# A change to a kernel

A Trainium2 kernel in raw Bass. Each change is traced through the code before it is run; then its result is given, and at the end why.

## The inputs

From the reference program:

~~~python
kernel_name = 'mk_conv_seq_d4_conv_nhwc384_r4_611aa4'
~~~

The reference program's inputs, by name, type and shape:

~~~text
x: float32 [4, 32, 32, 96]
L0_conv_sin: float32 [32, 32, 8]
L0_conv_cos: float32 [32, 32, 8]
L0_conv_mask: float32 [12, 1024, 1024]
L0_conv_pos_w: float32 [3, 3, 1, 96]
L0_conv_pos_b: float32 [96]
L0_conv_ln1_g: float32 [96]
L0_conv_ln1_b: float32 [96]
L0_conv_q_w: float32 [96, 96]
L0_conv_q_b: float32 [96]
L0_conv_k_w: float32 [96, 96]
L0_conv_k_b: float32 [96]
L0_conv_v_w: float32 [96, 96]
L0_conv_v_b: float32 [96]
L0_conv_lepe_w: float32 [5, 5, 1, 96]
L0_conv_lepe_b: float32 [96]
L0_conv_out_w: float32 [96, 96]
L0_conv_out_b: float32 [96]
L0_conv_ln2_g: float32 [96]
L0_conv_ln2_b: float32 [96]
L0_conv_fc1_w: float32 [96, 384]
L0_conv_fc1_b: float32 [384]
L0_conv_fc2_w: float32 [384, 96]
L0_conv_fc2_b: float32 [96]
L0_conv_dw_w: float32 [3, 3, 1, 384]
L0_conv_dw_b: float32 [384]
L1_conv_ln_g: float32 [96]
L1_conv_ln_b: float32 [96]
L1_conv_w_in: float32 [384, 96]
L1_conv_w_out: float32 [96, 192]
L1_conv_f_wih_fw: float32 [288, 192]
L1_conv_f_whh_fw: float32 [288, 96]
L1_conv_f_bih_fw: float32 [288]
L1_conv_f_bhh_fw: float32 [288]
L1_conv_f_wih_rv: float32 [288, 192]
L1_conv_f_whh_rv: float32 [288, 96]
L1_conv_f_bih_rv: float32 [288]
L1_conv_f_bhh_rv: float32 [288]
L1_conv_b_wih_fw: float32 [288, 192]
L1_conv_b_whh_fw: float32 [288, 96]
L1_conv_b_bih_fw: float32 [288]
L1_conv_b_bhh_fw: float32 [288]
L1_conv_b_wih_rv: float32 [288, 192]
L1_conv_b_whh_rv: float32 [288, 96]
L1_conv_b_bih_rv: float32 [288]
L1_conv_b_bhh_rv: float32 [288]
L2_conv_n1_g: float32 [96]
L2_conv_n1_b: float32 [96]
L2_conv_w_in: float32 [96, 192]
L2_conv_b_in: float32 [192]
L2_conv_k_conv: float32 [3, 3, 1, 192]
L2_conv_on_g: float32 [192]
L2_conv_on_b: float32 [192]
L2_conv_w_out: float32 [192, 96]
L2_conv_b_out: float32 [96]
L2_conv_n2_g: float32 [96]
L2_conv_n2_b: float32 [96]
L2_conv_w1: float32 [96, 384]
L2_conv_b1: float32 [384]
L2_conv_w2: float32 [384, 96]
L2_conv_b2: float32 [96]
L3_conv_n1_g: float32 [96]
L3_conv_n1_b: float32 [96]
L3_conv_w_in: float32 [96, 192]
L3_conv_b_in: float32 [192]
L3_conv_k_conv: float32 [3, 3, 1, 192]
L3_conv_on_g: float32 [192]
L3_conv_on_b: float32 [192]
L3_conv_w_out: float32 [192, 96]
L3_conv_b_out: float32 [96]
L3_conv_n2_g: float32 [96]
L3_conv_n2_b: float32 [96]
L3_conv_w1: float32 [96, 384]
L3_conv_b1: float32 [384]
L3_conv_w2: float32 [384, 96]
L3_conv_b2: float32 [96]
~~~

## The kernel

This version passes the check below. Parts that the changes do not touch are left out, as marked.

~~~python
import concourse.bass as bass
from concourse import mybir
from concourse.alu_op_type import AluOpType as ALU
from contextlib import ExitStack, contextmanager
F = mybir.dt.float32
BF = mybir.dt.bfloat16
H16 = mybir.dt.float16
ACT = mybir.ActivationFunctionType
AX = mybir.AxisListType
NB = 4
HH = 32
L = HH * HH
# ... lines 13 to 57 left out
def border(padded, width):
    _, _, rows, columns = padded.shape
    inner = slice(width, rows - width)
    return [padded[:, :, 0:width, :], padded[:, :, rows - width:rows, :],
            padded[:, :, inner, 0:width], padded[:, :, inner, columns - width:columns]]
# ... lines 63 to 246 left out
ND = 4
SCANS = ('f_fw', 'b_rv', 'f_rv', 'b_fw')
NG = 3
T = 16
NC = L // T
# ... lines 252 to 278 left out
def gru_weights(nc, ctx, wih_d, whh_d):
# ... lines 280 to 283 left out
    wi = sb("wi", [C + 2, 2, 3, ND * NG, 128], BF)
    wp = sb("wp", [C + 1, 2, ND * NG, 128], H16)
    unscale = sb("unscale", [C, 2])
    with ExitStack() as c:
# ... lines 288 to 295 left out
        clear(nc, "g", [wi[:, :, :, :, C:128], wp[:, :, :, C:128]])
# ... lines 297 to 336 left out
                                 ALU.add).then_inc(step, 1)
                ve.tensor_scalar(unscale[:, 0:1], power[0:C, :].bitcast(F), 2.0 ** -14, None, ALU.mult)
                ve.tensor_scalar(unscale[:, 1:2], power[0:C, :].bitcast(F), -2.0 ** -14, None,
                                 ALU.mult).then_inc(step, 1)
                ve.wait_ge(step, 5)
                by = scale[:, :].bitcast(F)
                ve.tensor_scalar(negated[:, :], by, -1.0, None, ALU.mult).then_inc(step, 1)
                ve.wait_ge(step, 7)
                of_gate = lambda t: t.rearrange("p (d g) c -> p d g c", g=NG)
                keep_way, update = of_gate(whole), of_gate(whole)[:, :, 1, :]
                ve.tensor_scalar(keep_way[:, :, 0, :], keep_way[:, :, 0, :], by[0:C + 1], None, ALU.mult)
                ve.tensor_scalar(keep_way[:, :, 2, :], keep_way[:, :, 2, :], by[0:C + 1], None, ALU.mult)
                ve.tensor_scalar(update, update, negated[0:C + 1, :], None, ALU.mult).then_inc(step, 1)
                for k in range(2):
                    gates = of_gate(wih[k][:, :, :])
                    for g, factor in ((0, by), (1, negated[:, :]), (2, by)):
                        ve.tensor_scalar(gates[:, :, g, :], gates[:, :, g, :], factor[0:K[k]], None, ALU.mult)
                ve.wait_ge(high, 1)
                ve.tensor_tensor(wp[:, 1, :, 0:C], whole, wp[:, 0, :, 0:C], ALU.subtract)
        split_bf16(nc, "g_wi", [(wih[k][:, :, :], rests[k][:, :, :], [wi[0:K[k], k, p, :, 0:C] for p in range(3)])
                                for k in range(2)])
    return wi, wp, unscale
def gru_phase(nc, inner, Y, wi, wp, unscale):
    with ExitStack() as c:
        def sb(n, s, d=F): return c.enter_context(nc.sbuf_tensor("g_" + n, s, d))
        def sem(n): return c.enter_context(semaphore(nc, "g_" + n))
        hp = [sb(f"hp{u}", [97, GC, 2], H16) for u in range(2)]
        gates = [sb(f"gates{u}", [C, GC, 6]) for u in range(2)]
        tn = [sb(f"tn{u}", [C, GC, 3]) for u in range(2)]
        e1 = [sb(f"e1{u}", [C, GC, 2]) for u in range(2)]
        hs = [sb(f"hs{u}", [C, 2, GC, 2]) for u in range(2)]
        zr_bank = {(u, k): c.enter_context(nc.psum_tensor(f"g_zr{u}{k}", [128, 2, 2, NB, 2 * T], F))
                   for u in range(2) for k in range(2)}
        n_bank = {(u, k): c.enter_context(nc.psum_tensor(f"g_n{u}{k}", [128, 4, 2 * NB, T], F))
                  for u in range(2) for k in range(2)}
        init, seen = sem("init"), sem("seen")
        pair = lambda n: [sem(f"{n}{u}") for u in range(2)]
        h1_ok, h2_ok, zr_mm, n_and_gates, pre, n_and_zh, h_ok, y_ok = map(
            pair, ("h1", "h2", "zr_mm", "n_and_gates", "pre", "n_and_zh", "h", "y"))
        block = c.enter_context(nc.Block())
        flat = lambda t: t.rearrange("p c e -> p (c e)")
        n_terms = {uk: t[:, 0:3].rearrange("p a c t -> p (a c) t").rearrange("p (c e) t -> p c e t", e=3)
                   for uk, t in n_bank.items()}
        column = lambda u, t: t if u == 0 else T - 1 - t
        def projections(pe, chunk, k, items):
            for d, g, half, i in items:
                u, K, (px, pw) = d // 2, (96, 98)[half], PRODUCTS[i]
                at = T + chunk * T if u == 0 else L - chunk * T
                o = n_terms[u, k][:, (d % 2) * NB:(d % 2 + 1) * NB, 2, :] if g == 2 else \
                    zr_bank[u, k][:, 1 - g, d % 2, :, 0:T]
                x = inner[0:K, half, px, :, bass.ds(at, T)]
                first = d % 2 == 0 and half == 0 and g != 1 and i == 0
                pe.matmul(o, wi[0:K, half, pw, d * NG + g, :], x, start=first, stop=False, skip_group_check=True)
        items = [(d, g, half, i) for d in range(ND) for g in range(NG) for half in range(2)
                 for i in range(len(PRODUCTS))]
        @block.tensor
        def _(pe):
            pe.wait_ge(init, 4)
            projections(pe, 0, 0, items)
            with pe.Fori(0, NC // UNROLL) as i:
                for kk in range(UNROLL):
                    k = kk % 2
                    for t in range(T):
                        s = (i * UNROLL + kk) * T + t
                        for u in range(2):
                            at = column(u, t)
                            for e, ok, parts in ((1, h1_ok, 2), (0, h2_ok, 1)):
                                pe.wait_ge(ok[u], s + 1)
                                for g in range(2):
                                    for d in range(2):
                                        for part in range(parts):
                                            mm = pe.matmul(zr_bank[u, k][:, 1 - g, d, :, at],
                                                           wp[0:97, part, (2 * u + d) * NG + g, :],
                                                           hp[u][0:97, d * NB:(d + 1) * NB, e], start=False,
                                                           stop=(e == 0), skip_group_check=True)
                            mm.then_inc(zr_mm[u], 1)
                            for d in range(2):
                                for part in range(2):
                                    mm = pe.matmul(n_terms[u, k][:, d * NB:(d + 1) * NB, 0:2, at],
                                                   wp[0:97, part, (2 * u + d) * NG + 2, :],
# ... lines 417 to 422 stand in the diff
        @block.vector
        def _(ve):
            for u in range(2):
                ve.memset(gates[u][:, :, :], 0.0).then_inc(init, 1)
                ve.wait_ge(init, 2 * u + 1)
                ve.memset(gates[u][:, :, 2:3], 1.0)
                ve.memset(hp[u][0:96, :, :], 0.0)
                ve.memset(hp[u][96:97, :, 1], 1.0)
                ve.memset(hp[u][96:97, :, 0], 0.0)
                ve.memset(hs[u][:, :, :, :], 0.0).then_inc(init, 1)
            ve.wait_ge(init, 4)
            for u in range(2):
                ve.sem_inc(h1_ok[u], 1)
                ve.sem_inc(h2_ok[u], 1)
                ve.sem_inc(y_ok[u], 1)
            def before_n(u, k, t, s):
                ve.wait_ge(n_and_gates[u], 2 * s + 2)
                ve.tensor_tensor_scan(flat(tn[u][:, :, :]), flat(gates[u][:, :, 0:6:2]),
                                      flat(n_terms[u, k][0:C, :, :, column(u, t)]),
                                      0.0, ALU.mult, ALU.add).then_inc(pre[u], 1)
            def z_times_h(u, t, s):
                ve.wait_ge(y_ok[u], s + 1)
                ve.scalar_tensor_tensor(e1[u][:, :, 1], gates[u][:, :, 3], -1.0, hs[u][:, 1 - t % 2, :, 1],
                                        ALU.add, ALU.mult).then_inc(n_and_zh[u], 1)
            def new_h(u, t, s):
                ve.wait_ge(n_and_zh[u], 2 * s + 2)
                keep = flat(gates[u][:, :, 0:6:3])
                ve.tensor_tensor_scan(flat(hp[u][0:C]), keep, flat(e1[u][:, :, :]), 0.0, ALU.mult,
                                      ALU.subtract).then_inc(h1_ok[u], 1)
                ve.tensor_tensor_scan(flat(hs[u][:, t % 2]), keep, flat(e1[u][:, :, :]), 0.0, ALU.mult,
                                      ALU.subtract).then_inc(h_ok[u], 1)
            def low_part(u, t, s):
                ve.wait_ge(h_ok[u], s + 1)
                ve.tensor_tensor(hp[u][0:C, :, 0], hs[u][:, t % 2, :, 1], hp[u][0:C, :, 1],
                                 ALU.subtract).then_inc(h2_ok[u], 1)
            with ve.Fori(0, NC // UNROLL) as i:
                for kk in range(UNROLL):
                    k = kk % 2
                    for t in range(T):
                        s = (i * UNROLL + kk) * T + t
                        before_n(0, k, t, s)
                        z_times_h(0, t, s)
                        new_h(0, t, s)
                        before_n(1, k, t, s)
                        low_part(0, t, s)
                        z_times_h(1, t, s)
                        new_h(1, t, s)
                        low_part(1, t, s)
        @block.scalar
        def _(act):
            to_gate, to_tanh = act.alloc_register("g_to_gate"), act.alloc_register("g_to_tanh")
            act.reg_load(to_gate, unscale[0:1, 0:1].bitcast(mybir.dt.int32))
            act.reg_load(to_tanh, unscale[0:1, 1:2].bitcast(mybir.dt.int32))
            act.preload_act_table(ACT.Sigmoid)
            with act.Fori(0, NC // UNROLL) as i:
                for kk in range(UNROLL):
                    k = kk % 2
                    for t in range(T):
                        s = (i * UNROLL + kk) * T + t
                        for u in range(2):
                            zr = zr_bank[u, k][0:C, :, :, :, column(u, t)].rearrange("p g d b -> p g (d b)")
                            act.wait_ge(zr_mm[u], s + 1)
                            act.activation(gates[u][:, :, 3:5].rearrange("p c g -> p g c"), zr, ACT.Sigmoid,
                                           scale=to_gate).then_inc(n_and_gates[u], 1)
                            act.wait_ge(pre[u], s + 1)
                            act.activation(e1[u][:, :, 0], tn[u][:, :, 2], ACT.Tanh,
                                           scale=to_tanh).then_inc(n_and_zh[u], 1)
        @block.gpsimd
        def _(po):
            yv = Y[:, :, :].rearrange("p d (b t) -> p d b t", b=NB)
            with po.Fori(0, NC // UNROLL) as i:
                for kk in range(UNROLL):
                    k = kk % 2
                    for t in range(T):
                        s = (i * UNROLL + kk) * T + t
                        for u in range(2):
                            po.wait_ge(h_ok[u], s + 1)
                            if u:
                                po.sem_inc(seen, 1)
                            h = hs[u][:, t % 2, :, 1].rearrange("p (d b) -> p d b", d=2)
                            token = s if u == 0 else L - 1 - s
                            po.tensor_copy(yv[:, 2 * u:2 * u + 2, :, bass.ds(token, 1)],
                                           h.unsqueeze(3)).then_inc(y_ok[u], 1)
# ... lines 506 to 842 left out
def retention_block(nc, d, x, v, vector_pairs, mean96, eps6, q_rows, k_rows, o_parts):
    with ExitStack() as outer:
# ... lines 845 to 851 left out
        with ExitStack() as ctx:
# ... lines 853 to 865 left out
            with nc.sbuf_tensor("r_xpad", [C, NB, HH + 2, HH + 2], F) as xpad:
# ... lines 867 to 1049 left out
def gru_block(nc, d, x, v, mean96, eps5):
    with ExitStack() as outer:
        z = outer.enter_context(nc.sbuf_tensor("s_z", [C, 2, N], F))
        with ExitStack() as mid:
            y = mid.enter_context(nc.sbuf_tensor("s_y", [C, ND, N], F))
            with ExitStack() as ctx:
                wi, wp, unscale = gru_weights(nc, ctx, d["L1_wih"], d["L1_whh"])
                inner = ctx.enter_context(nc.sbuf_tensor("s_inner", [C + 2, 2, 3, NB, L + 2 * T], BF))
                with ExitStack() as c2:
# ... lines 1059 to 1061 left out
                    with semaphore(nc, "s_cleared") as cleared, nc.Block() as block:
                        @block.gpsimd
                        def _(po):
                            po.memset(inner[0:C, :, :, :, 0:T], 0.0)
                            po.memset(inner[0:C, :, :, :, L + T:L + 2 * T], 0.0)
                            po.memset(inner[C:C + 2, 1, 0, :, :], 1.0)
                        @block.vector
                        def _(ve):
                            ve.memset(inner[C:C + 2, 1, 1:3, :, :], 0.0)
# ... lines 1071 to 1077 left out
                split_bf16(nc, "s_split", [(y[:, h, cols(b)], y[:, 2 + h, cols(b)],
                                            [inner[0:C, h, p, b, T:T + L] for p in range(3)])
                                           for b in range(NB) for h in range(2)])
                gru_phase(nc, inner, y, wi, wp, unscale)
# ... lines 1082 to 1126 left out
def ema_prepare(nc, ctx, layers):
# ... lines 1128 to 1133 left out
    with ExitStack() as c:
# ... lines 1135 to 1179 left out
        def _(pe):
            for i, w in enumerate(layers):
                raw, to = w["raw"], folded[:, i, :]
                for f in range(FT):
                    pe.matmul(to[:, 3 + f:4 + f], raw["w1"][:, f * 128:(f + 1) * 128], w["n2_b"],
                              start=(i == 0 and f == 0), stop=True, skip_group_check=True)
                for m in range(2):
                    pe.matmul(to[0:C, m:m + 1], raw["w_in"][:, m * C:(m + 1) * C], w["n1_b"], start=False, stop=True,
                              skip_group_check=True)
                for s in range(2):
                    mm = pe.matmul(to[0:C, 2:3], raw["w_out"][:, s, :], w["on_b"][:, s:s + 1], start=False,
                                   stop=(s == 1), skip_group_check=True)
# ... lines 1192 to 1194 left out
            for i, w in enumerate(layers):
                mm = pe.matmul(centred[:, i, :], centre[:, :], w["plain"][:, :], start=(i == 0), stop=True,
                               skip_group_check=True)
# ... lines 1198 to 1244 left out
def ema_layers(nc, layers, x, out, matrices):
# ... lines 1246 to 1252 left out
    with ExitStack() as c:
# ... lines 1254 to 1304 left out
        def _(pe):
# ... lines 1306 to 1310 left out
            def spread_half(to, h, parts, done):
                for j in range(4):
                    mm = pe.matmul(to[:, j * 128:(j + 1) * 128], spread[:, 4 * h + j, :], parts[:, :],
                                   start=(j == 0), stop=True, skip_group_check=True)
# ... lines 1315 to 1327 left out
            def mix_tile(m):
                w = slice(m * C, (m + 1) * C)
                for j in range(TURNS):
                    pe.matmul(mix[m][0:C, j * 128:(j + 1) * 128], tokens[:, j, w], along_rows[:, :],
                              start=(j % 4 == 0), stop=False, skip_group_check=True)
                for j in range(TURNS):
                    for h in range(2):
                        mm = pe.matmul(mix[m][0:C, h * BANK + j:(h + 1) * BANK:TURNS], tokens[:, TURNS + j, w],
                                       along_columns[:, h * 64:(h + 1) * 64], start=False, stop=(j == TURNS - 1),
                                       skip_group_check=True)
# ... lines 1338 to 1609 left out
def kernel(**inputs):
# ... lines 1611 to 1616 left out
    t = {"x": a["x"].reshape(N, C).T, "L0_mask": a["L0_conv_mask"]}
    for n in ("sin", "cos"):
        t["L0_" + n] = a["L0_conv_" + n].reshape(L, HD).T
    for n in ("pos_w", "lepe_w", "dw_w"):
        w = a["L0_conv_" + n]
        t["L0_" + n] = w.reshape(-1, w.shape[-1]).T
# ... lines 1623 to 1626 left out
    t["L1_w_in"], t["L1_w_out"] = a["L1_conv_w_in"].T, a["L1_conv_w_out"].T
    wih = _np.zeros((2 * C + 2, ND, NG * C), _np.float32)
    whh = _np.zeros((C + 1, ND, NG, C), _np.float32)
    for s, scan in enumerate(SCANS):
        ssm, way = scan.split("_")
        wih[:2 * C, s] = a[f"L1_conv_{ssm}_wih_{way}"].T
# ... lines 1633 to 1635 left out
        whh[:C, s] = a[f"L1_conv_{ssm}_whh_{way}"].T.reshape(C, NG, C)
        whh[C, s, 2] = bhh[2 * C:]
    t["L1_wih"], t["L1_whh"] = wih.reshape(2 * C + 2, ND * NG, C), whh.reshape(C + 1, ND * NG, C)
    for layer in ("L2", "L3"):
# ... lines 1640 to 1642 left out
        t[layer + "_k_conv"] = k.reshape(9, 2 * C).T
# ... lines 1644 to 1647 left out
    for table, names in (("channel_vectors", CHANNEL_VECTORS), ("hidden_vectors", HIDDEN_VECTORS)):
        t[table] = _np.concatenate([vectors[n].reshape(tiles, -1).T for n, tiles in names], axis=1)
# ... lines 1650 to 1658 left out
    return r.results[0]["out_x"].T.reshape(NB, HH, HH, C)
~~~

## The check

Each version is built for the chip and then run in the instruction-level simulator with its race detector on. The run must end, and the outputs must be finite and agree with the reference within bounds. A version can fail by a data race, a semaphore race, a deadlock, NaN or inf, wrong values, a read of memory that it has not written, or a refusal by the build. The simulator fills memory that was never written with NaN and refuses most reads of bytes that still belong to an earlier tile.

## Change 1, to the kernel above

~~~diff
--- before.py
+++ after.py
@@ -417,6 +417,11 @@
                                                    hp[u][0:97, d * NB:(d + 1) * NB, :],
                                                    start=False, stop=(part == 1), skip_group_check=True)
                             mm.then_inc(n_and_gates[u], 1)
+                            if u == 0:
+                                for half in range(2):
+                                    pe.matmul(zr_bank[u, 1 - k][:, half, :, :, T:2 * T], wi[0:96, 0, 0, 0, :],
+                                              inner[0:96, 0, 0, :, 0:2 * T], start=False, stop=False,
+                                              skip_group_check=True)
                             q = 2 * t + u
                             projections(pe, i * UNROLL + kk + 1, 1 - k,
                                         items[q * len(items) // (2 * T):(q + 1) * len(items) // (2 * T)])
~~~

### Trace

1. The diff has one hunk, in the tensor queue of `gru_phase`. After `mm.then_inc(n_and_gates[u], 1)` and before `projections(...)`, for `u == 0` only, it adds two matmuls per step (`half` 0 and 1). They write `zr_bank[0, 1 - k][:, half, :, :, T:2 * T]`, with stationary `wi[0:96, 0, 0, 0, :]` and moving `inner[0:96, 0, 0, :, 0:2 * T]`. No semaphore, wait or allocation changes.

2. Shape and bank. `zr_bank` is [128, 2, 2, 4, 32] fp32: 512 values, 2048 bytes, one bank. Each output is 2·4·16 = 128 columns, and the moving operand is 4·32 = 128 columns. Output and moving operand split differently, (2,4,16) against (4,32), though the counts agree. The output's d and b dims step 128 and 32 elements, so they fold to 8 steps of 32. Contraction is 96 on both sides and both inputs are bf16. The printed lines show no equal-shape rule; a small build risk remains.

3. Are the inputs written? `inner[0:C, ..., 0:T]` is set by the gpsimd memset, and T:T+L of the same parts by `split_bf16` with `inner[0:C, h, p, b, T:T + L]`; h = 0, p = 0 and all four b are covered, so columns 0:32 are complete. `wi` columns 0:C come from the split and C:128 from `clear`. Both precede `gru_phase`, and `projections` already reads `wi[0:96, 0, 0, 0, :]`. Inside the phase gpsimd writes only Y, and nothing printed writes `inner`.

4. Do the new columns meet live ones? Projections write `0:T`; recurrent matmuls and the sigmoid use `column(u, t)`, which lies in 0..15. The new writes are columns 16..31 of each row. Nothing printed reads those, so their values, however often they accumulate, do not enter the gates.

5. Do the accumulate bits suffer? The added matmuls use `start=False`, so they clear nothing; they set bits only on their own columns. The Trainium skill's PSUM page gives bits per 32-partition quadrant and fp32 column, so columns 0..15 keep theirs. At s = 0 they write bank (0,1) before its first `start=True`. Stale bits there could add to old contents, even NaN, but only in unread columns. Then the projection d=0, g=0, half=0, i=0 clears the bank's bits and overwrites its own target. The first projection on each other target finds clear bits and overwrites; the later ones add. At t = 1..15 the extra writes again touch only 16..31.

6. Bank collision at a chunk turn: could ACT still read (0,1-k) from the previous chunk when the write arrives? Take s = 16, k = 1; the target is bank (0,0), last read by the sigmoid of s = 15. PE has waited `h1_ok[0] >= 17`. Its initial increment is 1, so the seventeenth comes from `new_h(0, 15, 15)`. That followed `before_n`, waiting `n_and_gates[0] >= 32`: sixteen from PE and sixteen from ACT. PE issues its sixteenth at s = 15, and ACT cannot contribute a seventeenth before `zr_mm[0] >= 17`. PE likewise cannot give a seventeenth before h1_ok reaches 17. So the sigmoid of s = 15 has completed.

7. Middle trip, s = 20, k = 1: ACT reads zr (0,1) and zr (1,1), VectorE reads n (·,1), and the extra matmuls write zr (0,0). Nobody reads that bank during this chunk.

8. Last step of a chunk, s = 31, k = 1: the extra writes hit bank (0,0), which ACT reads at s = 32. ACT waits `zr_mm[0] >= 33`, incremented by a later matmul. The tensor-engine page states that matmuls complete in program order, so the increment covers them. First trip: s = 0 writes (0,1), which `projections` for q = 0 already touches immediately afterwards, following the same waits.

9. Could the additions stall or disturb a count? `mm` is not reassigned, and both increments are attached before the new lines. The added matmuls wait on nothing. Queue work grows, but each semaphore total stays 2 per step for `n_and_gates[u]` and 1 for `zr_mm[u]`.

10. After the phase, bits on columns 16..31 may remain set. Printed later groups begin a bank with a start: `start=(j == 0)` in `spread_half`, `start=(j % 4 == 0)` in `mix_tile`, and `start=(i == 0 and f == 0)` for `folded`. Most other later matmuls are left out, so nothing is concluded about them.

11. Weighing: no data, ordering or count fault emerges. The riskiest access is the write to (0,1-k) at t = 0, closed by `pe.wait_ge(ok[u], s + 1)` through `new_h` and `before_n`. The unequal operand shapes leave a lesser doubt about the build. The added work looks like filler in spare columns, and the version is expected to pass.

Verdict before the run: it passes the check (chance of passing: 86 in 100).

### Result

The version read memory that it had not written, or went out of bounds.

~~~text
RuntimeError: Attempt to read data for psum tensor g_zr01 (id: 67) accessed memory that's potentially conflicting with
  - s_in_product0 (line 142, 
~~~

## Trying a fix

Step 5 saw the event but took it as harmless because the columns are unread. The message says that data of `g_zr01`, the bank `zr_bank[0, 1]`, was read while its bytes still counted as `s_in_product0`; line 142 belongs to that tensor, likely an earlier owner, and the text is cut there. At s = 0, k is 0, so the added matmul with `start=False` targets this bank before `projections` gives its first start. Only bank (0,0) was started by `projections(pe, 0, 0, items)`. With written-bits still set, accumulation reads the old bytes. The repair tried here is to clear the bank before the first added write. A start on that write does so without relying on the left-out length of `PRODUCTS`, as moving the block would.

~~~diff
--- before.py
+++ after.py
@@ -421,5 +421,5 @@
                                 for half in range(2):
                                     pe.matmul(zr_bank[u, 1 - k][:, half, :, :, T:2 * T], wi[0:96, 0, 0, 0, :],
-                                              inner[0:96, 0, 0, :, 0:2 * T], start=False, stop=False,
+                                              inner[0:96, 0, 0, :, 0:2 * T], start=(t == 0 and half == 0), stop=False,
                                               skip_group_check=True)
                             q = 2 * t + u
~~~

At t = 0 the first added matmul clears the bits of its bank over all four quadrants and overwrites; `half` 1 then finds clear bits. The projection's own start follows, so its sums begin clean. The new risk is clearing live sums, but the next chunk's sums are not begun, and the old chunk's sigmoids are done by the `h1_ok` wait. No count or allocation changes. The unequal operand shapes remain a small doubt. Chance of passing: 91 in 100.

The patched version passed the check.

The run confirms that a start on the first added write of each chunk removes the refused read; the patched version was not run on a chip. The patch cures the fault and gives up no part of the change. "Only bank (0,0) was started" is too narrow: the projections ahead of the loop start all four k = 0 banks, two of `zr_bank` and two of `n_bank`. The earlier owner was a guess marked "likely".

## Why change 1 failed

By the Trainium skill's PSUM page, a matmul without `first_mm` adds where the written-bit is set, so it also reads. Before the change, the first matmul into the bank was the projection that starts it, so nothing read the old contents.

On a chip the sum of the unpatched change lands in columns 16 to 31, which no printed line reads, and the start that follows clears the bits. By the printed code only the checker objects.

The trace in hindsight. Step 5 reached the place and closed it wrongly: "Stale bits there could add to old contents, even NaN, but only in unread columns." It assumed that an unread result makes the access harmless, although the simulator "refuses most reads of bytes that still belong to an earlier tile". The order was visible before the run: ahead of the loop only the k = 0 banks are projected.

Step 3 asked who wrote the inputs `wi` and `inner`, but not who wrote the accumulated output. Step 11 picked the right access, t = 0, but closed it with `pe.wait_ge(ok[u], s + 1)`. That wait orders engines and does nothing to the bits. The counts in steps 6 and 8 hold: 17 for `h1_ok`, 32 for `n_and_gates`, 33 for `zr_mm`. The shape doubt in step 2 did not materialise: the patched version keeps the same operand shapes.

To carry over. When a matmul with `start=False` is added, find what precedes it on the first trip: a `start=True` of the same tile in the same bank and quadrants, or a write of zeros through the same tile over its columns. If there is neither, it reads, wherever the written-bits are still set, whatever the bank's earlier owner left, and this check refuses that even when nobody reads the result.
